# A change to a kernel

A Trainium2 kernel in Tile. Each change is traced through the code before it is run; then its result is given, and at the end why.

## The inputs

The reference program's inputs, by name, type and shape:

~~~text
L0_attn_a_x: float32 [8, 1024, 256]
L0_attn_a_delta_W: float32 [256, 256]
L0_attn_a_delta_b: float32 [256]
L0_attn_a_B_W: float32 [16, 256]
L0_attn_a_B_b: float32 [16]
L0_attn_a_C_W: float32 [16, 256]
L0_attn_a_C_b: float32 [16]
L0_attn_a_A_log: float32 [256, 16]
L0_attn_a_dt_bias: float32 [256]
L0_attn_a_tau: float32 [16]
L0_attn_a_Wi_W: float32 [16, 256]
L0_attn_a_Wi_b: float32 [16]
L0_attn_a_Wr_W: float32 [16, 16]
L0_attn_a_sel_W: float32 [256, 16]
L0_attn_a_sel_b: float32 [256]
L0_attn_a_h0: float32 [1, 16]
L0_attn_b_Wq: float32 [256, 256]
L0_attn_b_Wk: float32 [256, 256]
L0_attn_b_Wv: float32 [256, 256]
L0_attn_b_Wf: float32 [16, 256]
L0_attn_b_Wg1: float32 [16, 256]
L0_attn_b_Wg2: float32 [256, 16]
L0_attn_b_ln_w: float32 [256]
L0_attn_b_Wo: float32 [256, 256]
L0_ffn_Wr: float32 [256, 8]
L0_ffn_W1: float32 [8, 256, 1024]
L0_ffn_W2: float32 [8, 1024, 256]
~~~

## The kernel

This version passes the check below. Parts that the changes do not touch are left out, as marked.

~~~python
from contextlib import ExitStack
from itertools import chain
import concourse.bass as bass
import concourse.tile as tile
from concourse import mybir
from concourse.masks import make_identity
from concourse._compat import with_exitstack
F32 = mybir.dt.float32
F32R = mybir.dt.float32r
BF16 = mybir.dt.bfloat16
I32 = mybir.dt.int32
AF = mybir.ActivationFunctionType
ALU = mybir.AluOpType
AX = mybir.AxisListType
PSUM = bass.MemoryType.PSUM
DRAM = bass.MemoryType.DRAM
IOA = bass.IndirectOffsetOnAxis
P = 128
D = 256
L = 1024
NJ = L // P
NS = 16
# ... lines 23 to 25 left out
C_M, C_R, C_P, C_ID = 256, 257, 258, 259
EPS = 1e-5
BIG = 16384.0
def drain(gen):
    for _ in gen:
        pass
class Builder:
    def __init__(self, ctx, tc, aps, out):
        self.ctx, self.tc, self.nc = ctx, tc, tc.nc
        self.a = aps
        self.out = out
        self.x = aps["x"]
        self.NB = self.x.shape[0]
# ... lines 39 to 49 stand in the diff
        self.ident = T("ident", [P, P])
        make_identity(nc, self.ident)
        self.mhalf = T("mhalf", [P, NJ])
        nc.vector.memset(self.mhalf, -0.5)
        self.ones = T("ones", [P, P])
        nc.vector.memset(self.ones, 1.0)
        self.onesb = T("onesb", [P, P], BF16)
        nc.vector.memset(self.onesb, 1.0)
        self.trib = T("trib", [P, P], BF16)
        nc.vector.memset(self.trib, 1.0)
        nc.gpsimd.affine_select(
            self.trib, self.trib, pattern=[[1, P]], compare_op=ALU.is_ge,
            fill=0.0, base=0, channel_multiplier=-1,
# ... lines 63 to 67 left out
        nc.vector.tensor_scalar(self.tokbig, self.tokbig, BIG, None, ALU.add)
# ... lines 69 to 84 left out
        for i in range(2):
            self.disp.append(dr.tile([NE * self.CAP, RW], F32, name=f"disp{i}", tag=f"disp{i}"))
        self.x2 = dr.tile([self.NTOK, D], F32, name="x2", tag="x2")
        self.xres = dr.tile([self.NTOK, D], F32, name="xres", tag="xres")
        self.cdram = dr.tile([NB, NS, L], F32, name="cdram", tag="cdram")
# ... lines 90 to 101 left out
    def scatter(self, dst, nrows, idx, src, group):
        nc, tc = self.nc, self.tc
        s = nc.gpsimd.indirect_dma_start(
            dst, IOA(idx, 0), src, None, bounds_check=nrows - 1, oob_is_err=False
        )
        tc.declare_no_dep(s.ins, group=group, reason="each scatter writes rows of its own")
        tc.add_to_no_dep_group(group, s.ins)
    def ln_stats(self, pool, x3, tag, n=NJ):
        nc = self.nc
        st = pool.tile([P, n, 6], F32, name=f"st_{tag}", tag=f"st_{tag}")
        mv = pool.tile([P, n, 2], F32, name=f"mv_{tag}", tag=f"mv_{tag}")
        rs = pool.tile([P, n], F32, name=f"rs_{tag}", tag=f"rs_{tag}")
        nb = pool.tile([P, n], F32, name=f"nb_{tag}", tag=f"nb_{tag}")
        for j in range(n):
            nc.vector.bn_stats(st[:, j, :], x3[:, j, 0:D])
            if j % 4 == 3:
                yield
        for j in range(n):
            nc.vector.bn_aggr(mv[:, j, :], st[:, j, :])
        nc.vector.tensor_scalar(rs, mv[:, :, 1], EPS, None, ALU.add)
        nc.vector.tensor_scalar(nb, mv[:, :, 0], -1.0, None, ALU.mult)
        nc.gpsimd.tensor_tensor(rs, rs, self.mhalf[:, 0:n], ALU.pow)
        nc.gpsimd.tensor_tensor(nb, nb, rs, ALU.mult)
        yield
        return nb, rs
    def ssm_pools(self):
        tc = self.tc
        s = self.ssm_ctx = ExitStack()
        self.ssm_c = s.enter_context(tc.tile_pool(name="ssm_c", bufs=1))
        self.p1 = s.enter_context(tc.tile_pool(name="ssm_1", bufs=1))
        self.p2 = s.enter_context(tc.tile_pool(name="ssm_2", bufs=2))
        self.p3 = s.enter_context(tc.tile_pool(name="ssm_3", bufs=3))
        self.psu = s.enter_context(tc.tile_pool(name="ps_u", bufs=3, space=PSUM))
        self.psy = s.enter_context(tc.tile_pool(name="ps_y", bufs=1, space=PSUM))
        self.psm = s.enter_context(tc.tile_pool(name="ps_m", bufs=1, space=PSUM))
    def ssm_setup(self):
        nc, a = self.nc, self.a
# ... lines 139 to 163 stand in the diff
        self.mask = T("mask", [P, 2, NS])
        self.invA = T("invA", [P, 2, NS])
        nc.scalar.activation(amag, al, AF.Exp)
        nc.vector.tensor_scalar(self.negA, amag, -1.0, None, ALU.mult)
        nc.vector.tensor_scalar(self.mask, amag, 1e-6, None, ALU.is_lt)
        nc.vector.tensor_scalar(amag, amag, 1e-6, None, ALU.max)
        nc.vector.reciprocal(amag, amag)
        nc.vector.scalar_tensor_tensor(self.invA, self.mask, 1.0, amag, ALU.subtract, ALU.mult)
        self.dbias = T("dbias", [P, 2])
        nc.vector.tensor_tensor(self.dbias, db, dtb, ALU.add)
        self.diag = T("diag", [P, 2 * NS, P])
        mcnt = T("mcnt", [P, 1])
        nc.vector.tensor_reduce(mcnt, self.mask, AX.XY, ALU.add)
        mp = self.psm.tile([P, 512], F32, name="mp", tag="m")
        nc.tensor.matmul(mp[0:1, 0:1], mcnt, self.ones[:, 0:1], start=True, stop=True)
        self.mflag = T("mflag", [1, 1], I32)
        nc.vector.tensor_copy(self.mflag, mp[0:1, 0:1])
        rp = self.psm.tile([P, 512], F32, name="rp", tag="m")
        nc.tensor.matmul(rp[:NS, 0:1], wrT, self.h0, start=True, stop=True)
        self.cellb = T("cellb", [NS, 1])
        nc.vector.tensor_tensor(self.cellb, rp[:NS, 0:1], wib, ALU.add)
        nc.vector.tensor_scalar(self.cellb, self.cellb, 2.0, None, ALU.mult)
        self.rtau = T("rtau", [NS, 1])
        nc.vector.tensor_scalar(self.rtau, tau, 0.1, 10.0, ALU.max, ALU.min)
        nc.vector.reciprocal(self.rtau, self.rtau)
        nc.vector.tensor_scalar(self.rtau, self.rtau, 0.1, None, ALU.mult)
    def set_diag(self, col):
        for i in range(2 * NS):
# ... lines 192 to 229 stand in the diff
        cp = psm.tile([P, 512], F32, name=f"cp{b}", tag="m")
        for k in range(2):
            nc.tensor.matmul(cp[:NS, 0:1], self.wiT[:, k, :], gc[:, k : k + 1], start=(k == 0), stop=(k == 1))
        nh = p2.tile([NS, 1], F32, name=f"nh{b}", tag="nh")
        nc.scalar.activation(nh, cp[:NS, 0:1], AF.Exp, bias=self.cellb, scale=2.0)
        nc.vector.tensor_scalar(nh, nh, 1.0, None, ALU.add)
        nc.vector.reciprocal(nh, nh)
        nc.vector.tensor_scalar(nh, nh, -2.0, 1.0, ALU.mult, ALU.add)
        nc.vector.tensor_tensor(nh, nh, self.h0, ALU.subtract)
        nc.vector.scalar_tensor_tensor(nh, nh, self.rtau, self.h0, ALU.mult, ALU.add)
        yield
# ... lines 241 to 288 stand in the diff
                        start=(k == 0), stop=(k == 1),
# ... lines 290 to 299 stand in the diff
            nc.gpsimd.tensor_tensor(dl[:, e, :], dl[:, e, :], l1[:, e, :], ALU.add)
            nc.scalar.activation(l1[:, e, :], w[:, e, :], AF.Identity, bias=1.0)
            yield
# ... lines 303 to 312 stand in the diff
            for g in list(bg):
                if next(g, self) is self:
                    bg.remove(g)
        def ld_c(b, n):
            cbcs[b, n] = p3.tile([P, L], F32, name=f"cbc{b}_{n}", tag="cbc", bufs=4)
            nc.sync.dma_start(cbcs[b, n], self.cdram[b, n].partition_broadcast(P))
        def mk_u(b, n, js):
            S = SS[b]
            if (b, n) not in uts:
                uts[b, n] = p2.tile([P, NJ, D], F32, name=f"ut{b}_{n}", tag="ut")
            for j in js:
                nc.scalar.activation(
                    uts[b, n][:, j, :], S["xn"][:, j, :], AF.Copy, scale=S["bt"][:, j, n : n + 1]
                )
        def mk_a(b, n, dh):
            av = avs[b, n, dh] = p3.tile([P, L], F32, name=f"a{b}_{n}_{dh}", tag="av", bufs=4)
            nc.scalar.activation(av, SS[b]["dl"][:, dh, :], AF.Exp, scale=self.negA[:, dh, n : n + 1])
        def mk_t(b, n, dh, hf):
            u = us[b, n, dh, hf] = self.psu.tile([P, 512], F32, name=f"u{b}_{n}_{dh}_{hf}", tag="u")
            for q in range(4):
                nc.tensor.transpose(
                    u[:, q * P : (q + 1) * P], uts[b, n][:, hf * 4 + q, dh * P : (dh + 1) * P], self.ident
                )
        def mk_y(b, n, dh, hf):
            if (b, dh) not in ys:
                ys[b, dh] = self.psy.tile([P, L], F32, name=f"y{b}_{dh}", tag=f"y{dh}")
            c0 = hf * 512
            nc.tensor.matmul(
                ys[b, dh][:, c0 : c0 + 512], self.diag[:, dh * NS + n, :], hvs[b, n, dh][:, c0 : c0 + 512],
                start=(n == 0), stop=(n == NS - 1),
            )
            if hf == 1:
                del hvs[b, n, dh]
                if n == NS - 1:
                    S = SS[b]
                    if dh == 0:
                        S["yT"] = p1.tile([P, 2, L], F32, name=f"yT{b}", tag="w")
                    nc.scalar.activation(
                        S["yT"][:, dh, :], ys.pop((b, dh)), AF.Copy, scale=S["sel"][:, dh : dh + 1]
                    )
                    if dh == 1:
                        bg.append(finish(b, SS.pop(b)))
        def scan_half(b, n, dh, hf):
            av, hv, u = avs[b, n, dh], hvs[b, n, dh], us.pop((b, n, dh, hf))
            c0 = hf * 512
            if masked:
                nc.vector.tensor_tensor(u, SS[b]["dl"][:, dh, c0 : c0 + 512], u, ALU.mult)
            else:
                nc.vector.scalar_tensor_tensor(u, av[:, c0 : c0 + 512], -1.0, u, ALU.add, ALU.mult)
            nc.vector.tensor_tensor_scan(
# ... lines 363 to 371 stand in the diff
        mk_t(*units[0], 1)
        LAG = 4
        NU = len(units)
        for i in range(NU + LAG):
            if i < NU:
                b, n, dh = units[i]
                if n == 0 and dh == 0:
# ... lines 379 to 385 stand in the diff
                    ld_c(b + 1, 1)
                if i + 2 - dh < NU:
                    nx = units[i + 2 - dh]
                    mk_u(nx[0], nx[1], range(4 * dh, 4 * dh + 4))
                if i + 2 < NU:
                    mk_a(*units[i + 2])
            for hf in range(2):
                if i + 1 < NU:
                    mk_t(*units[i + 1], hf)
                if i >= LAG:
                    mk_y(*units[i - LAG], hf)
            if i < NU:
                hvs[b, n, dh] = p3.tile([P, L], F32, name=f"h{b}_{n}_{dh}", tag="hv", bufs=7)
                for hf in range(2):
                    scan_half(b, n, dh, hf)
                nc.gpsimd.tensor_tensor(hvs[b, n, dh], hvs[b, n, dh], cbcs[b, n], ALU.mult)
                avs.pop((b, n, dh))
# ... lines 403 to 405 left out
    def ssm_out(self, b, S, masked, then):
        nc = self.nc
        yT = S["yT"]
        rows = self.p2.tile([P, NJ, RW], F32, name=f"rows{b}", tag="rows")
        xres = self.xres[b * L : (b + 1) * L, :].rearrange("(j p) d -> p j d", p=P)
        nc.sync.dma_start(rows[:, :, 0:D], (self.x[b] if masked else self.xres[b * L : (b + 1) * L, :]).rearrange("(j p) d -> p j d", p=P))
        for q in range(4):
            tp = self.psm.tile([P, 512], F32, name=f"yt{b}_{q}", tag="m")
            for i in range(2):
                for dh in range(2):
                    j = 2 * q + i
                    nc.tensor.transpose(
                        tp[:, i * D + dh * P : i * D + (dh + 1) * P], yT[:, dh, j * P : (j + 1) * P], self.ident
                    )
            nc.vector.tensor_tensor(
                rows[:, 2 * q : 2 * q + 2, 0:D], tp.rearrange("p (i d) -> p i d", d=D),
                rows[:, 2 * q : 2 * q + 2, 0:D], ALU.add,
            )
            yield
        if masked:
            nc.sync.dma_start(xres, rows[:, :, 0:D])
        elif self.stop == "x1":
            nc.sync.dma_start(self.out[b * L : (b + 1) * L, :].rearrange("(j p) d -> p j d", p=P), rows[:, :, 0:D])
        if not masked:
            yield from self.router(b, rows, 0, self.x2, self.p2, self.psm, "m")
    def router(self, b, rows, i, dst, pool, psm, tag):
        nc = self.nc
        NT = NJ
        disp, base = self.disp[i], self.bases[i]
        nb, rs = yield from self.ln_stats(pool, rows, "r")
        eng = nc.vector if b == self.NB - 1 else nc.gpsimd
        lgs = pool.tile([P, NT, NE], F32, name=f"lgs{i}_{b}", tag="r_lgs")
        for qt in range(4):
            j0 = 2 * qt
            t = pool.tile([P, 2, D], F32, name=f"t{i}_{b}_{qt}", tag="rt", bufs=1)
            for q in range(2):
                j = j0 + q
                eng.tensor_scalar(
                    t[:, q, :], rows[:, j, 0:D], rs[:, j : j + 1], nb[:, j : j + 1], ALU.mult, ALU.add
                )
            yield
            tT = pool.tile([P, 2, 256], F32, name=f"tT{i}_{b}_{qt}", tag="rt2", bufs=1)
            tp = psm.tile([P, 512], F32, name=f"rtp{i}_{b}_{qt}", tag=tag)
            for k in range(2):
                for q in range(2):
                    nc.tensor.transpose(
                        tp[:, k * 256 + q * P : k * 256 + (q + 1) * P], t[:, q, k * P : (k + 1) * P], self.ident
                    )
            nc.scalar.copy(tT.rearrange("p k t -> p (k t)"), tp)
            eng.tensor_tensor(t, t, rows[:, j0 : j0 + 2, 0:D], ALU.add)
            nc.sync.dma_start(
                dst[b * L + j0 * P : b * L + (j0 + 2) * P, :].rearrange("(j p) d -> p j d", p=P), t
            )
            yield
            lg = psm.tile([P, 512], F32, name=f"lg{i}_{b}_{qt}", tag=tag)
# ... lines 461 to 466 left out
            nc.vector.tensor_copy(
                lgs[:, j0 : j0 + 2, :].rearrange("p j e -> p (j e)"), lg[:, 0 : 2 * NE]
            )
            yield
        def S(name, shape, dt=F32):
            return pool.tile(shape, dt, name=f"{name}{i}_{b}", tag=f"r_{name}")
        def bc(ap):
# ... lines 474 to 479 left out
        nc.vector.tensor_tensor(ex, lgs, bc(mx), ALU.subtract)
# ... lines 481 to 483 left out
        nc.vector.tensor_reduce(se, ex, AX.X, ALU.add)
# ... lines 485 to 487 left out
        nc.vector.tensor_tensor(sc, sc, bj(self.rank), ALU.mult)
        nc.vector.tensor_reduce(mx, sc, AX.X, ALU.max)
        oh = S("oh", [P, NT, NE])
        nc.vector.tensor_tensor(oh, sc, bc(mx), ALU.is_equal)
# ... lines 492 to 495 left out
        for j in range(NT):
            nc.vector.tensor_tensor(ohc[:, j + 1, :], ohc[:, j, :], ohb[:, j, :], ALU.add)
        yield
        pp = psm.tile([P, 512], F32, name=f"pp{i}_{b}", tag=tag)
# ... lines 500 to 504 left out
        nc.vector.tensor_tensor(pos, pp[:, 0:W].rearrange("p (j e) -> p j e", e=NE), bj(base), ALU.add)
        nc.vector.tensor_tensor(base, base, pp[:, W : W + NE], ALU.add)
        kp = S("kp", [P, NT, NE])
        nc.vector.tensor_tensor(kp, pos, bj(self.elim), ALU.is_lt)
        nc.vector.tensor_tensor(kp, kp, oh, ALU.mult)
        nc.vector.tensor_tensor(pos, pos, oh, ALU.mult)
        kept = S("kept", [P, NT])
        flat = S("flat", [P, NT])
        nc.vector.tensor_reduce(kept, kp, AX.X, ALU.add)
        nc.vector.tensor_reduce(flat, pos, AX.X, ALU.add)
        tb = self.tokbig[:, b * NT : (b + 1) * NT]
        nc.vector.tensor_tensor(flat, flat, tb, ALU.subtract)
        nc.vector.tensor_tensor(flat, flat, kept, ALU.mult)
        nc.vector.tensor_tensor(flat, flat, tb, ALU.add)
        ix = S("ix", [P, NT], I32)
        nc.vector.tensor_copy(ix, flat)
        nc.vector.tensor_copy(rows[:, :, C_M], nb)
        nc.vector.tensor_copy(rows[:, :, C_R], rs)
        nc.vector.tensor_copy(rows[:, :, C_ID].bitcast(I32), self.tok[:, b * NT : (b + 1) * NT])
        yield
        for j in range(NT):
            self.scatter(disp[:, :], NE * self.CAP, ix[:, j : j + 1], rows[:, j, :], f"disp{i}")
            if j % 2:
# ... lines 528 to 556 stand in the diff
        s = self.gla_ctx = ExitStack()
        cp = s.enter_context(tc.tile_pool(name="gla_c", bufs=1))
        self.g1 = s.enter_context(tc.tile_pool(name="gla_1", bufs=1))
        self.g2 = s.enter_context(tc.tile_pool(name="gla_2", bufs=2))
        self.pa = s.enter_context(tc.tile_pool(name="ps_a", bufs=2, space=PSUM))
        self.pc = s.enter_context(tc.tile_pool(name="ps_c", bufs=1, space=PSUM))
        def T(name, shape, dt=F32):
            return cp.tile(shape, dt, name=name, tag=name)
        def split(name, src, shape):
            hi, lo = T(name + "h", shape, F32R), T(name + "l", shape, F32R)
            nc.scalar.copy(hi, src)
            nc.vector.tensor_tensor(lo, src, hi.bitcast(F32), ALU.subtract)
            return hi, lo
        scr = self.g2.tile([P, NJ, RW], F32, name="scr", tag="gx", bufs=2).rearrange("p j c -> p (j c)")
# ... lines 571 to 575 left out
        raw = self.g2.tile([P, NJ, RW], F32, name="wqkvr", tag="gx", bufs=2)
# ... lines 577 to 596 left out
        nc.vector.tensor_scalar(raw, raw, 0.5, None, ALU.mult)
# ... lines 598 to 623 left out
        nc.vector.tensor_tensor(
            self.wg2[32:48, :], wg2r[32:48, :], wg2h[32:48, :].bitcast(F32), ALU.subtract
# ... lines 626 to 635 left out
        for i in range(2):
            nc.vector.tensor_reduce(self.par[:, i : i + 1], bd[:, i::2, 0], AX.X, ALU.add)
# ... lines 638 to 673 left out
        self.fdram = self.dr.tile([self.NB, 2, 64 * 3 * P], BF16, name="fdram", tag="fdram")
        self.adram = self.dr.tile([self.NB, 2, 64 * 3 * P], BF16, name="adram", tag="adram")
# ... lines 676 to 679 left out
        for k in range(2):
            nc.vector.tensor_scalar(wor[:, k, :], wor[:, k, :], lw[:, k : k + 1], None, ALU.mult)
# ... lines 682 to 687 left out
        nc.vector.tensor_tensor(
            self.wo, wor, cm[:, 0:D].unsqueeze(1).to_broadcast([P, 2, D]), ALU.subtract
# ... lines 690 to 700 left out
    def gla_load(self, b, S):
        xt = S["xt"] = self.g2.tile([P, NJ, RW], F32, name=f"gx{b}", tag="gx", bufs=2)
        self.nc.sync.dma_start(
            xt[:, :, 0:D], self.x2[b * L : (b + 1) * L, :].rearrange("(j p) d -> p j d", p=P)
        )
    def gla_pre(self, b, hf):
        t = self.gts[b, hf] = self.g1.tile([P, 4, D], F32, name=f"gt{b}_{hf}", tag="gt")
        r0 = b * L + hf * 512
        self.nc.sync.dma_start(t, self.x2[r0 : r0 + 512, :].rearrange("(j p) d -> p j d", p=P))
    def gla_prep(self, b, hf, S):
# ... lines 711 to 714 left out
        nb, rs = yield from self.ln_stats(g1, t, "g", 4)
        for q in range(4):
            nc.gpsimd.tensor_scalar(
                t[:, q, :], t[:, q, :], rs[:, q : q + 1], nb[:, q : q + 1], ALU.mult, ALU.add
# ... lines 719 to 721 left out
        for _ in range(self.lagp):
# ... lines 723 to 726 left out
        for k in range(2):
            tp = pa.tile([P, 512], F32, name=f"gtp{b}_{k}_{hf}", tag="a")
            for q in range(4):
                nc.tensor.transpose(tp[:, q * P : (q + 1) * P], t[:, q, k * P : (k + 1) * P], self.ident)
            nc.scalar.copy(th[:, k, :], tp)
            nc.vector.tensor_tensor(tl[:, k, :], tp, th[:, k, :].bitcast(F32), ALU.subtract)
            yield
        if (b, hf) != (self.NB - 1, 1):
# ... lines 735 to 746 left out
        nc.vector.tensor_tensor(g1T[64:80, :], fp[64:80, :], gh[64:80, :].bitcast(F32), ALU.subtract)
        yield
        yield
        zp = pa.tile([P, 512], F32, name=f"gz{b}_{hf}", tag="a")
        for q in range(4):
            nc.tensor.transpose(
                zp[:, q * 16 : (q + 1) * 16], fT[96:112, q * P : (q + 1) * P], self.ident[96:112, 96:112]
# ... lines 754 to 756 left out
        nc.vector.tensor_scalar(f, zp[:, 0:64], 0.0, None, ALU.min)
        nc.scalar.activation(w, zp[:, 0:64], AF.Abs)
        nc.scalar.activation(w, w, AF.Exp, scale=-1.0)
        H["f"], H["w"] = f, w
        yield
    def gla_cum(self, b, hf, H):
# ... lines 763 to 765 left out
        l1 = g1.tile([P, 64], F32, name=f"fl{b}_{hf}", tag="fl")
        nc.scalar.activation(l1, w, AF.Ln, bias=1.0)
        nc.vector.tensor_tensor(f, f, l1, ALU.subtract)
        nc.vector.tensor_scalar(l1, w, 1.0, -1.0, ALU.add, ALU.add)
        nc.vector.tensor_tensor(w, w, l1, ALU.subtract)
        nc.vector.tensor_tensor(f, f, w, ALU.subtract)
# ... lines 772 to 776 left out
    def silu(self, z, parts):
# ... lines 778 to 780 left out
        for out, r, cols in parts:
            nc.vector.scalar_tensor_tensor(out, th[r, cols], 1.0, z[r, cols], ALU.add, ALU.mult)
    def gla_proj(self, b, hf, S):
# ... lines 784 to 831 left out
        for pr in range(2):
            tp = pa.tile([P, 512], F32, name=f"kTp{b}_{hf}_{pr}", tag="a")
# ... lines 834 to 901 left out
    def phase_gla(self):
# ... lines 903 to 906 left out
        NB = self.NB
        SS = {0: {}}
        drain(self.gla_prep(0, 0, SS[0]))
        next(setup)
        self.gla_st(0, SS[0])
        drain(self.gla_proj(0, 0, SS[0]))
        units = [(b, hf, i) for b in range(NB) for hf in range(2) for i in range(8)]
        NU = len(units)
        Ws, Ps, sbs, kvs, ovs, its, ogs, prs = {}, {}, {}, {}, {}, {}, {}, {}
# ... lines 916 to 964 left out
            pt = Ps[n] = g2.tile([P, 512], F32, name=f"P{n}", tag="P")
# ... lines 966 to 975 left out
        def mk_sb(n):
            st = SS[units[n][0]]["st"]
            sb = sbs[n] = g2.tile([P, 2, P], F32, name=f"sb{n}", tag="sb", bufs=3)
            nc.vector.tensor_tensor(
                sb, st, self.bdmask.rearrange("p h v -> p (h v)").unsqueeze(1).to_broadcast([P, 2, P]), ALU.mult
            )
        def upd(n):
            b, hf, i = units[n]
            S = SS[b]
            st = S["st"]
            for blk in range(2):
                nc.vector.scalar_tensor_tensor(
                    st[:, blk], st[:, blk], S[hf]["dec"][:, blk, i : i + 1], kvs[n // 2][:, blk, i % 2, :],
                    ALU.mult, ALU.add,
# ... lines 990 to 992 left out
        def mk_i(n):
            b, hf, i = units[n]
# ... lines 995 to 998 left out
            for blk in range(2):
                nc.tensor.matmul(
                    its[n // 2][:, blk, c, :], sb[:, blk], SS[b][hf]["qt"][:, blk, i * 64 : (i + 1) * 64],
                    start=True, stop=True,
                )
        def mk_o(n):
            b, hf, i = units[n]
            H, q, c = SS[b][hf], i // 2, i % 2
# ... lines 1007 to 1019 left out
            it = g2.tile([P, 2, 2, 64], F32, name=f"is{n}", tag="is", bufs=1)
# ... lines 1021 to 1025 left out
            nc.vector.tensor_tensor(o, o, it, ALU.add)
            og = ogs[n // 2] = g2.tile([P, 2, P], F32, name=f"og{n}", tag="og", bufs=4)
            nc.vector.scalar_tensor_tensor(
                og, H["gate"][:, :, q * P : (q + 1) * P], 1.0, o.rearrange("p k c t -> p k (c t)"), ALU.add, ALU.mult
            )
        def mk_st(m):
# ... lines 1032 to 1037 left out
            st6, mv, rs = prs[m // 2]
            og = ogs[m]
            tp = pa.tile([P, 512], F32, name=f"otp{m}", tag="a")
            for k in range(2):
                nc.tensor.transpose(tp[:, k * P : (k + 1) * P], og[:, k, :], self.ident)
            nc.vector.bn_stats(st6[:, m % 2, :], tp[:, 0:D])
            if m % 2:
                for q in range(2):
                    nc.vector.bn_aggr(mv[:, q, :], st6[:, q, :])
                nc.vector.tensor_scalar(rs, mv[:, :, 1], 4.0 * EPS, None, ALU.add)
                nc.gpsimd.tensor_tensor(rs, rs, self.mhalf[:, 0:2], ALU.pow)
        def mk_w(m):
            b, j = m // NJ, m % NJ
            rs = prs[m // 2][2]
# ... lines 1052 to 1055 left out
            xt = SS[b]["xt"]
            nc.vector.scalar_tensor_tensor(
                xt[:, j, 0:D], yp[:, 0:D], rs[:, m % 2 : m % 2 + 1], xt[:, j, 0:D], ALU.mult, ALU.add
            )
            if j == NJ - 1:
                if self.stop == "x3":
                    nc.sync.dma_start(
                        self.out[b * L : (b + 1) * L, :].rearrange("(j p) d -> p j d", p=P), xt[:, :, 0:D]
                    )
                todo.append((b, xt))
        def chain_b(b):
            yield from self.gla_prep(b, 1, SS[b])
            yield from self.gla_proj(b, 1, SS[b])
            if b + 1 < NB:
                SS[b + 1] = {}
                yield from self.gla_prep(b + 1, 0, SS[b + 1])
                self.gla_st(b + 1, SS[b + 1])
                while cur[0] < 16 * b + 8:
                    yield
                yield from self.gla_proj(b + 1, 0, SS[b + 1])
        next(setup)
        self.gla_load(0, SS[0])
# ... lines 1078 to 1085 left out
        for n in range(NU + 4):
            if n < NU:
                b, hf, i = units[n]
                cur[0] = n
                if hf == 0 and i == 0:
                    if b:
                        self.gla_load(b, SS[b])
# ... lines 1093 to 1121 left out
        if self.stop != "x3":
            drain(self.router(b, xt, 1, self.out, self.g1, pa, "a"))
# ... lines 1124 to 1129 left out
    def phase_moe(self, i, dst):
        nc, tc, a = self.nc, self.tc, self.a
        with ExitStack() as s:
            wp = s.enter_context(tc.tile_pool(name=f"moe_w{i}", bufs=2))
            p2 = s.enter_context(tc.tile_pool(name=f"moe_2{i}", bufs=2))
            pst = s.enter_context(tc.tile_pool(name=f"moe_pt{i}", bufs=2, space=PSUM))
            ps1 = s.enter_context(tc.tile_pool(name=f"moe_p1{i}", bufs=3, space=PSUM))
            ps2 = s.enter_context(tc.tile_pool(name=f"moe_p2{i}", bufs=3, space=PSUM))
# ... lines 1138 to 1144 left out
            def weights(e):
                W = {}
                for nm, src, shp in (
                    ("w1", a["W1"][e].rearrange("(k p) f -> p k f", p=P), [P, 2, DFF]),
                    ("w2", a["W2"][e].rearrange("(c p) d -> p c d", p=P), [P, 8, D]),
                ):
                    raw = wp.tile(shp, F32, name=f"{nm}raw{i}_{e}", tag=f"{nm}raw")
                    nc.sync.dma_start(raw, src)
# ... lines 1153 to 1155 left out
                    nc.gpsimd.tensor_tensor(lo, raw, hi.bitcast(F32), ALU.subtract)
                    W[nm] = (hi, lo)
                return W
            def slots(e, g0, ng):
                r0 = e * self.CAP + g0 * P
                rows = p2.tile([P, 4, RW], F32, name=f"sl{i}_{e}_{g0}", tag="sl", bufs=3)
# ... lines 1162 to 1164 left out
                t = p2.tile([P, 4, D], F32, name=f"st{i}_{e}_{g0}", tag="st")
                for q in range(ng):
                    nc.gpsimd.tensor_scalar(
                        t[:, q, :], rows[:, q, 0:D], rows[:, q, C_R : C_R + 1], rows[:, q, C_M : C_M + 1],
                        ALU.mult, ALU.add,
                    )
                N = ng * P
                xh = p2.tile([P, 2, 512], F32R, name=f"xh{i}_{e}_{g0}", tag="xh")
                xl = p2.tile([P, 2, 512], F32R, name=f"xl{i}_{e}_{g0}", tag="xl")
                for k in range(2):
                    tp = pst.tile([P, 512], F32, name=f"mt{i}_{e}_{g0}_{k}", tag="mt")
                    for q in range(ng):
                        nc.tensor.transpose(tp[:, q * P : (q + 1) * P], t[:, q, k * P : (k + 1) * P], self.ident)
                    nc.scalar.copy(xh[:, k, 0:N], tp[:, 0:N])
                    nc.vector.tensor_tensor(xl[:, k, 0:N], tp[:, 0:N], xh[:, k, 0:N].bitcast(F32), ALU.subtract)
                return rows, xh, xl
            def up(e, g0, ng, W, X):
                N = ng * P
                rows, xh, xl = X
                hh = p2.tile([P, 8, 512], F32R, name=f"hh{i}_{e}_{g0}", tag="hh")
                hl = p2.tile([P, 8, 512], F32R, name=f"hl{i}_{e}_{g0}", tag="hl")
                wh, wl = W["w1"]
                for f in range(8):
# ... lines 1188 to 1196 left out
                    nc.scalar.activation(hh[:, f, 0:N], pt[:, 0:N], AF.Relu)
                    nc.vector.scalar_tensor_tensor(
                        hl[:, f, 0:N], pt[:, 0:N], 0.0, hh[:, f, 0:N].bitcast(F32), ALU.max, ALU.subtract
                    )
                return hh, hl
            def down(e, g0, ng, W, X, H):
# ... lines 1203 to 1205 left out
                res = p2.tile([P, 4, D], F32, name=f"res{i}_{e}_{g0}", tag="res")
                for q in range(ng):
# ... lines 1208 to 1215 left out
                    nc.vector.scalar_tensor_tensor(
                        res[:, q, :], pt, rows[:, q, C_P : C_P + 1], rows[:, q, 0:D], ALU.mult, ALU.add
                    )
                    self.scatter(
                        dst, self.NTOK, rows[:, q, C_ID : C_ID + 1].bitcast(I32), res[:, q, :], f"comb{i}"
                    )
            work = [(e, g0, ng) for e in range(NE) for g0, ng in groups]
            W = {0: weights(0)}
            X = slots(*work[0])
            for n, (e, g0, ng) in enumerate(work):
                H = up(e, g0, ng, W[e], X)
                if g0 == 0 and e + 1 < NE:
                    W[e + 1] = weights(e + 1)
                Xn = slots(*work[n + 1]) if n + 1 < len(work) else None
                down(e, g0, ng, W[e], X, H)
                X = Xn
@with_exitstack
# ... lines 1233 to 1239 stand in the diff
    if stop == "x2":
        K.phase_moe(0, K.x2[:, :])
        tc.nc.sync.dma_start(out, K.x2[:, :])
        return
    K.phase_moe(0, K.x2[:, :])
    K.phase_gla()
    if stop == "x3":
        return
    K.phase_moe(1, out)
def layout(inputs):
    import numpy as np
    def A(n):
        return np.asarray(inputs[n])
    r = {
        "x": A("L0_attn_a_x"),
        "A_log": A("L0_attn_a_A_log"),
        "WiT": A("L0_attn_a_Wi_W").T,
        "selT": A("L0_attn_a_sel_W").T,
        "dWT": A("L0_attn_a_delta_W").T,
        "BCWT": np.concatenate([A("L0_attn_a_B_W").T, A("L0_attn_a_C_W").T], axis=1),
        "WrecT": A("L0_attn_a_Wr_W").T,
        "sel_b": A("L0_attn_a_sel_b"),
        "delta_b": A("L0_attn_a_delta_b"),
        "dt_bias": A("L0_attn_a_dt_bias"),
        "B_b": A("L0_attn_a_B_b"),
        "C_b": A("L0_attn_a_C_b"),
        "Wi_b": A("L0_attn_a_Wi_b"),
        "tau": A("L0_attn_a_tau"),
        "h0": A("L0_attn_a_h0"),
# ... lines 1269 to 1279 left out
def kernel(**inputs):
    import numpy as np
    import concourse.bacc as bacc
    from concourse.bass_utils import run_bass_kernel_spmd
    arrays = {f"in_{k}": v for k, v in layout(inputs).items()}
    nc = bacc.Bacc("TRN2", target_bir_lowering=False, num_devices=1)
    aps = {
        k[3:]: nc.dram_tensor(k, v.shape, mybir.dt.from_np(v.dtype), kind="ExternalInput").ap()
        for k, v in arrays.items()
    }
    nb = arrays["in_x"].shape[0]
    out = nc.dram_tensor("out", [nb * L, D], F32, kind="ExternalOutput").ap()
# ... lines 1292 to 1294 left out
    return np.asarray(r.results[0]["out"]).reshape(nb, L, D)
~~~

## The check

Each version is built for the chip and then run in the instruction-level simulator with its race detector on. The run must end, and the outputs must be finite and agree with the reference within bounds. A version can fail by a data race, a semaphore race, a deadlock, NaN or inf, wrong values, a read of memory that it has not written, or a refusal by the build. The simulator fills memory that was never written with NaN and refuses most reads of bytes that still belong to an earlier tile. Tile gives a tile its slot at its first write; tiles of one tag take their slots in the order in which the code first writes them, while other ready work may be reordered; a deadlock over slots is found when the kernel is built.

## Change 1, to the kernel above

~~~diff
--- before.py
+++ after.py
@@ -39,11 +39,13 @@
         self.NTOK = self.NB * L
         self.CAP = int(1.25 * self.NTOK / NE)
         assert self.CAP % P == 0
+    def pools(self):
+        tc, ctx = self.tc, self.ctx
+        self.c = ctx.enter_context(tc.tile_pool(name="const", bufs=1))
+        self.dr = ctx.enter_context(tc.tile_pool(name="dram", bufs=1, space=DRAM))
     def setup(self):
-        nc, tc, ctx, a = self.nc, self.tc, self.ctx, self.a
-        NB = self.NB
-        c = self.c = ctx.enter_context(tc.tile_pool(name="const", bufs=1))
-        dr = self.dr = ctx.enter_context(tc.tile_pool(name="dram", bufs=1, space=DRAM))
+        nc, a = self.nc, self.a
+        NB, c, dr = self.NB, self.c, self.dr
         def T(name, shape, dt=F32):
             return c.tile(shape, dt, name=name, tag=name)
         self.T = T
@@ -139,25 +141,25 @@
         cp = self.ssm_c
         def T(name, shape, dt=F32):
             return cp.tile(shape, dt, name=name, tag=name)
-        def load(name, ap, shape):
+        def load(name, ap, shape, eng=nc.sync):
             t = T(name, shape)
-            nc.sync.dma_start(t, ap)
+            eng.dma_start(t, ap)
             return t
-        al = load("al", a["A_log"].rearrange("(k p) n -> p k n", p=P), [P, 2, NS])
+        al = load("al", a["A_log"].rearrange("(k p) n -> p k n", p=P), [P, 2, NS], nc.scalar)
+        wrT = load("wrT", a["WrecT"], [NS, NS], nc.scalar)
+        self.h0 = load("h0", a["h0"].rearrange("o n -> n o"), [NS, 1], nc.scalar)
+        wib = load("wib", a["Wi_b"].rearrange("(n o) -> n o", o=1), [NS, 1])
+        tau = load("tau", a["tau"].rearrange("(n o) -> n o", o=1), [NS, 1])
         self.wiT = load("wiT", a["WiT"].rearrange("(k p) n -> p k n", p=P), [P, 2, NS])
-        self.selT = load("selT", a["selT"], [NS, D])
+        self.selT = load("selT", a["selT"], [NS, D], nc.scalar)
+        selb = load("selb", a["sel_b"].rearrange("(k p) -> p k", p=P), [P, 2], nc.scalar)
         self.dwT = load("dwT", a["dWT"].rearrange("(k p) e -> p k e", p=P), [P, 2, D])
-        self.bcT = load("bcT", a["BCWT"].rearrange("(k p) n -> p k n", p=P), [P, 2, 2 * NS])
-        wrT = load("wrT", a["WrecT"], [NS, NS])
-        selb = load("selb", a["sel_b"].rearrange("(k p) -> p k", p=P), [P, 2])
         db = load("db", a["delta_b"].rearrange("(k p) -> p k", p=P), [P, 2])
         dtb = load("dtb", a["dt_bias"].rearrange("(k p) -> p k", p=P), [P, 2])
+        self.bcT = load("bcT", a["BCWT"].rearrange("(k p) n -> p k n", p=P), [P, 2, 2 * NS], nc.scalar)
         self.bcb = T("bcb", [2 * NS, 1])
-        nc.sync.dma_start(self.bcb[0:NS, :], a["B_b"].rearrange("(n o) -> n o", o=1))
-        nc.sync.dma_start(self.bcb[NS : 2 * NS, :], a["C_b"].rearrange("(n o) -> n o", o=1))
-        wib = load("wib", a["Wi_b"].rearrange("(n o) -> n o", o=1), [NS, 1])
-        tau = load("tau", a["tau"].rearrange("(n o) -> n o", o=1), [NS, 1])
-        self.h0 = load("h0", a["h0"].rearrange("o n -> n o"), [NS, 1])
+        nc.scalar.dma_start(self.bcb[0:NS, :], a["B_b"].rearrange("(n o) -> n o", o=1))
+        nc.scalar.dma_start(self.bcb[NS : 2 * NS, :], a["C_b"].rearrange("(n o) -> n o", o=1))
         self.selb = selb
         amag = T("amag", [P, 2, NS])
         self.negA = T("negA", [P, 2, NS])
@@ -192,38 +194,46 @@
             self.nc.vector.tensor_scalar(
                 self.diag[:, i, :], self.ident, col[:, i // NS, i % NS : i % NS + 1], None, ALU.mult
             )
-    def load_x(self, b, S):
-        xn = S["xn"] = self.p2.tile([P, NJ, D], F32, name=f"xn{b}", tag="xn")
+    def own(self, S, key, shape, b):
+        if key not in S:
+            S[key] = self.p2.tile(shape, F32, name=f"{key}{b}", tag=key)
+        return S[key]
+    def load_x(self, b, S, alone=False):
+        xn = self.own(S, "xn", [P, NJ, D], b)
         src = self.x[b].rearrange("(j p) d -> p j d", p=P)
         for h in range(2):
-            self.nc.sync.dma_start(xn[:, 4 * h : 4 * h + 4, :], src[:, 4 * h : 4 * h + 4, :])
+            eng = self.nc.scalar if alone and h else self.nc.sync
+            eng.dma_start(xn[:, 4 * h : 4 * h + 4, :], src[:, 4 * h : 4 * h + 4, :])
     def prelude(self, b, S, alone=False):
         nc = self.nc
         p1, p2, psm = self.p1, self.p2, self.psm
-        if "xn" not in S:
+        if "xn" not in S or "again" in S:
             self.load_x(b, S)
         xn = S["xn"]
-        nb, rs = yield from self.ln_stats(p2, xn, "a")
-        eng = nc.vector if alone else nc.gpsimd
-        for j in range(NJ):
-            eng.tensor_scalar(
-                xn[:, j, :], xn[:, j, :], rs[:, j : j + 1], nb[:, j : j + 1], ALU.mult, ALU.add
-            )
-            if j % 2:
-                yield
         xnT = p1.tile([P, 2, L], F32, name=f"xnT{b}", tag="xnT")
         ga = p2.tile([P, 2, 2], F32, name=f"ga{b}", tag="ga")
-        for k in range(2):
-            for hf in range(2):
-                tp = psm.tile([P, 512], F32, name=f"tp{b}_{k}_{hf}", tag="m")
-                for q in range(4):
-                    nc.tensor.transpose(
-                        tp[:, q * P : (q + 1) * P], xn[:, hf * 4 + q, k * P : (k + 1) * P], self.ident
+        for j0, nj in ((0, 4), (4, 4)) if alone else ((0, NJ),):
+            nb, rs = yield from self.ln_stats(p2, xn[:, j0 : j0 + nj, :], "r" if j0 else "a", nj)
+            for j in range(nj):
+                xj, rj, nj_ = xn[:, j0 + j, :], rs[:, j : j + 1], nb[:, j : j + 1]
+                if alone and j == 1:
+                    nc.scalar.activation(xj, xj, AF.Identity, bias=nj_, scale=rj)
+                else:
+                    eng = nc.vector if alone and j != 3 else nc.gpsimd
+                    eng.tensor_scalar(xj, xj, rj, nj_, ALU.mult, ALU.add)
+                if j % 2:
+                    yield
+            for hf in range(j0 // 4, (j0 + nj) // 4):
+                for k in range(2):
+                    tp = psm.tile([P, 512], F32, name=f"tp{b}_{k}_{hf}", tag="m")
+                    for q in range(4):
+                        nc.tensor.transpose(
+                            tp[:, q * P : (q + 1) * P], xn[:, hf * 4 + q, k * P : (k + 1) * P], self.ident
+                        )
+                    nc.scalar.activation(
+                        xnT[:, k, hf * 512 : (hf + 1) * 512], tp, AF.Copy, accum_out=ga[:, k, hf : hf + 1]
                     )
-                nc.scalar.activation(
-                    xnT[:, k, hf * 512 : (hf + 1) * 512], tp, AF.Copy, accum_out=ga[:, k, hf : hf + 1]
-                )
-                yield
+                    yield
         gc = p2.tile([P, 2], F32, name=f"gc{b}", tag="gc")
         nc.vector.tensor_tensor(gc, ga[:, :, 0], ga[:, :, 1], ALU.add)
         nc.vector.tensor_scalar(gc, gc, 1.0 / L, None, ALU.mult)
@@ -241,48 +251,47 @@
         sp = psm.tile([P, 512], F32, name=f"sp{b}", tag="m")
         for k in range(2):
             nc.tensor.matmul(sp[:, k : k + 1], self.selT[:, k * P : (k + 1) * P], nh, start=True, stop=True)
-        sel = p2.tile([P, 2], F32, name=f"sel{b}", tag="sel")
+        sel = self.own(S, "sel", [P, 2], b)
         nc.vector.tensor_tensor(sel, sp[:, 0:2], self.selb, ALU.add)
         nc.scalar.activation(sel, sel, AF.Exp, scale=-1.0)
         nc.vector.tensor_scalar(sel, sel, 1.0, None, ALU.add)
         nc.vector.reciprocal(sel, sel)
-        S["sel"] = sel
         yield
         dw = p1.tile([P, 2, D], F32, name=f"dw{b}", tag="dw")
         bc = p1.tile([P, 2, 2 * NS], F32, name=f"bc{b}", tag="bc")
         for k in range(2):
             nc.vector.tensor_scalar(dw[:, k, :], self.dwT[:, k, :], sel[:, k : k + 1], None, ALU.mult)
             nc.vector.tensor_scalar(bc[:, k, :], self.bcT[:, k, :], sel[:, k : k + 1], None, ALU.mult)
-        cT = p1.tile([2 * NS, L], F32, name=f"cT{b}", tag="cT")
-        for hf in range(2):
-            cps = psm.tile([P, 512], F32, name=f"cps{b}_{hf}", tag="m")
-            for k in range(2):
-                nc.tensor.matmul(
-                    cps[: 2 * NS, :], bc[:, k, :], xnT[:, k, hf * 512 : (hf + 1) * 512],
-                    start=(k == 0), stop=(k == 1),
-                )
-            nc.scalar.activation(
-                cT[:, hf * 512 : (hf + 1) * 512], cps[: 2 * NS, :], AF.Identity, bias=self.bcb
-            )
-            yield
-        nc.sync.dma_start(self.cdram[b], cT[NS:, :])
-        bp = psm.tile([P, 512], F32, name=f"bp{b}", tag="m")
-        for j in range(NJ):
-            nc.tensor.transpose(
-                bp[:, j * NS : (j + 1) * NS], cT[0:NS, j * P : (j + 1) * P], self.ident[0:NS, 0:NS]
-            )
-        bt = p2.tile([P, NJ, NS], F32, name=f"bt{b}", tag="bt")
-        nc.vector.tensor_copy(bt, bp[:, 0 : NJ * NS].rearrange("p (j n) -> p j n", n=NS))
-        S["bt"] = bt
-        yield
-        dl = p2.tile([P, 2, L], F32, name=f"dl{b}", tag="dl")
-        S["dl"] = dl
+        dl = self.own(S, "dl", [P, 2, L], b)
         w = p1.tile([P, 2, L], F32, name=f"w{b}", tag="w")
         l1 = p1.tile([P, 2, L], F32, name=f"l1{b}", tag="l1")
-        for e in range(2):
+        def bc_rows():
+            cT = p1.tile([2 * NS, L], F32, name=f"cT{b}", tag="cT")
+            for hf in range(2):
+                cps = psm.tile([P, 512], F32, name=f"cps{b}_{hf}", tag="m")
+                for k in range(2):
+                    nc.tensor.matmul(
+                        cps[: 2 * NS, :], bc[:, k, :], xnT[:, k, hf * 512 : (hf + 1) * 512],
+                        start=(k == 0), stop=(k == 1),
+                    )
+                nc.scalar.activation(
+                    cT[:, hf * 512 : (hf + 1) * 512], cps[: 2 * NS, :], AF.Identity, bias=self.bcb
+                )
+                yield
+            nc.sync.dma_start(self.cdram[b], cT[NS:, :])
+            bp = psm.tile([P, 512], F32, name=f"bp{b}", tag="m")
+            for j in range(NJ):
+                nc.tensor.transpose(
+                    bp[:, j * NS : (j + 1) * NS], cT[0:NS, j * P : (j + 1) * P], self.ident[0:NS, 0:NS]
+                )
+            bt = self.own(S, "bt", [P, NJ, NS], b)
+            nc.vector.tensor_copy(bt, bp[:, 0 : NJ * NS].rearrange("p (j n) -> p j n", n=NS))
+            yield
+        def z_rows(e):
             db = self.dbias[:, e : e + 1]
             for hf in range(2):
-                zp = psm.tile([P, 512], F32, name=f"zp{b}_{e}_{hf}", tag="m")
+                pool, tag = (self.psu, "u") if alone else (psm, "m")
+                zp = pool.tile([P, 512], F32, name=f"zp{b}_{e}_{hf}", tag=tag)
                 for k in range(2):
                     nc.tensor.matmul(
                         zp, dw[:, k, e * P : (e + 1) * P], xnT[:, k, hf * 512 : (hf + 1) * 512],
@@ -290,10 +299,28 @@
                     )
                 cols = slice(hf * 512, (hf + 1) * 512)
                 nc.scalar.activation(w[:, e, cols], zp, AF.Abs, bias=db)
-                nc.scalar.activation(dl[:, e, cols], zp, AF.Relu, bias=db)
+                if alone:
+                    nc.vector.tensor_scalar(dl[:, e, cols], zp, db, 0.0, ALU.add, ALU.max)
+                else:
+                    nc.scalar.activation(dl[:, e, cols], zp, AF.Relu, bias=db)
                 yield
             nc.scalar.activation(w[:, e, :], w[:, e, :], AF.Exp, scale=-1.0)
             yield
+        if alone:
+            yield from z_rows(0)
+            yield from bc_rows()
+            yield from z_rows(1)
+            for e in range(2):
+                nc.scalar.activation(l1[:, e, :], w[:, e, :], AF.Ln, bias=1.0)
+                c = self.p3.tile([P, L], F32, name=f"c{b}_{e}", tag="hv", bufs=7)
+                nc.vector.tensor_scalar(c, w[:, e, :], 1.0, None, ALU.add)
+                nc.vector.scalar_tensor_tensor(c, c, 1.0, w[:, e, :], ALU.subtract, ALU.subtract)
+                nc.vector.tensor_tensor(dl[:, e, :], dl[:, e, :], l1[:, e, :], ALU.add)
+                nc.vector.tensor_tensor(dl[:, e, :], dl[:, e, :], c, ALU.subtract)
+            return
+        yield from bc_rows()
+        for e in range(2):
+            yield from z_rows(e)
         nc.scalar.activation(l1, w, AF.Ln, bias=1.0)
         yield
         for e in range(2):
@@ -303,10 +330,11 @@
             nc.vector.scalar_tensor_tensor(w[:, e, :], l1[:, e, :], 1.0, w[:, e, :], ALU.subtract, ALU.subtract)
             nc.gpsimd.tensor_tensor(dl[:, e, :], dl[:, e, :], w[:, e, :], ALU.subtract)
             yield
-    def ssm_run(self, masked, spawn, finish, SS):
+    def ssm_run(self, masked, batches, spawn, finish, SS):
         nc = self.nc
         p1, p2, p3 = self.p1, self.p2, self.p3
-        units = [(b, n, dh) for b in range(self.NB) for n in range(NS) for dh in range(2)]
+        units = [(b, n, dh) for b in batches for n in range(NS) for dh in range(2)]
+        b0, b1 = batches[0], batches[-1]
         bg = []
         cbcs, uts, avs, us, hvs, ys = {}, {}, {}, {}, {}, {}
         def tick():
@@ -363,9 +391,9 @@
                 hv[:, c0 : c0 + 512], av[:, c0 : c0 + 512], u,
                 0.0 if hf == 0 else hv[:, 511:512], ALU.mult, ALU.add,
             )
-        ld_c(0, 0)
-        ld_c(0, 1)
-        mk_u(0, 0, range(NJ))
+        ld_c(b0, 0)
+        ld_c(b0, 1)
+        mk_u(b0, 0, range(NJ))
         mk_a(*units[0])
         mk_a(*units[1])
         mk_t(*units[0], 0)
@@ -379,7 +407,7 @@
                     spawn(b, bg, SS)
                 if dh == 0 and n + 2 < NS:
                     ld_c(b, n + 2)
-                if dh == 0 and n == NS - 1 and b + 1 < self.NB:
+                if dh == 0 and n == NS - 1 and b < b1:
                     while bg:
                         tick()
                     ld_c(b + 1, 0)
@@ -528,29 +556,31 @@
                 yield
     def phase_ssm(self):
         nc, tc = self.nc, self.tc
-        self.ssm_pools()
-        self.ssm_setup()
         flag = nc.values_load(self.mflag[0:1, 0:1], min_val=0, max_val=D * NS)
-        def run(masked, SS):
+        def run(masked, batches, SS):
             def spawn(b, bg, SS):
-                if b == 0 and not masked:
+                if masked:
+                    return
+                if b == 0:
                     bg.append(self.init_all())
                 if b + 1 < self.NB:
                     SS[b + 1] = {}
                     bg.append(self.prelude(b + 1, SS[b + 1]))
-            self.ssm_run(masked, spawn, lambda b, S: self.ssm_out(b, S, masked, None), SS)
+            self.ssm_run(masked, batches, spawn, lambda b, S: self.ssm_out(b, S, masked, None), SS)
+        drain(self.prelude(0, self.S0, alone=True))
+        self.set_diag(self.invA)
         with tc.If(flag > 0) as cond:
             self.set_diag(self.mask)
-            SS = {0: {}}
-            drain(self.prelude(0, SS[0]))
-            run(True, SS)
+            for b in range(self.NB):
+                S = dict(self.S0, again=True)
+                drain(self.prelude(b, S))
+                run(True, [b], {b: S})
+            drain(self.prelude(0, dict(self.S0, again=True)))
+            self.set_diag(self.invA)
         with cond.Else():
             for b in range(self.NB):
                 nc.scalar.dma_start(self.xres[b * L : (b + 1) * L, :], self.x[b])
-        S0 = {}
-        drain(self.prelude(0, S0, alone=True))
-        self.set_diag(self.invA)
-        run(False, {0: S0})
+        run(False, list(range(self.NB)), {0: self.S0})
         self.ssm_ctx.close()
     def gla_setup(self):
         nc, tc, a = self.nc, self.tc, self.a
@@ -1233,7 +1263,12 @@
 def hybrid_block(ctx, tc, aps, out, stop=None):
     K = Builder(ctx, tc, aps, out)
     K.stop = stop
+    K.pools()
+    K.ssm_pools()
+    K.S0 = {}
+    K.load_x(0, K.S0, alone=True)
     K.setup()
+    K.ssm_setup()
     K.phase_ssm()
     if stop == "x1":
         return
~~~

### Trace

1. Hunks in order.
- `pools()` split from `setup()`: `const` and `dram` pools open first.
- `ssm_setup`: loads reordered, several moved to the ACT queue.
- `own()` and `load_x`: `xn`, `sel`, `dl`, `bt` (pool `p2`, bufs=2) are reused when `S` holds them; with `alone`, half of `xn` loads from ACT.
- `prelude` norm: with `alone`, two passes of 4 rows with stat tags "a" and "r"; one row of each pass on ScalarE.
- `bc_rows` and `z_rows`: with `alone`, `zp` goes to `psu` tag "u", `dl` is written by VectorE, and tiles `c` use `p3` tag "hv".
- `ssm_run` takes `batches`, `b0`, `b1`.
- `phase_ssm`: the alone prelude and `set_diag(invA)` move before the `If`; the `If` body reuses the tiles of `S0`.
- `hybrid_block`: `pools`, `ssm_pools`, `load_x`, `setup`, `ssm_setup`, `phase_ssm`.

2. Pool order. Before: const, dram, ssm pools. After: the same. `setup()` now allocates const tiles after the ssm pools are entered, and addresses come at scheduling time. `load_x` uses `self.p2` and `self.x`, both set by then. `mflag` is written in `ssm_setup`, before `values_load`.

3. DMA queues. The moved loads are plain fp32 copies with no cast. The Trainium skill, "DMA: Bandwidth & Descriptors", gives plain copies to SP or ACT alike. The two `xn` halves write rows 0:4 and 4:8, which are disjoint. Completion is not ordered between them, but each reader depends on its own half through Tile's tracking.

4. Alone norm. `"xn" in S0` and no "again", so `xn` is not reloaded. Pass (0,4): `ln_stats(p2, xn[:,0:4,:], "a", 4)` reads `x3[:, j, 0:D]` for j=0..3, yields at j=3, uses `mhalf[:, 0:4]`. j=0 and j=2 go to VectorE, j=3 to GpSimd (SBUF only). j=1 goes to ScalarE: `Identity(rs*x + nb)` with two `[P,1]` SBUF pointers, the same formula as `x*rs + nb`. `hf in range(0,1)` writes `ga[:,0,0]` and `ga[:,1,0]`. Pass (4,4): tag "r", rows 4..7, `range(1,2)` writes `ga[:,k,1]`. All four `ga` entries exist before `gc`. The name `nj_` does not shadow `nj`. Not alone: (0,8), `range(0,2)`, the old work with the loops swapped.

5. Tag "r" sharing. `st_r`, `mv_r`, `rs_r`, `nb_r` in `p2` are the router's tags, sized for n=8. The prelude's tiles are smaller and dead after row 7, before the `If`. No growth and no held slot.

6. `z_rows` alone. `zp` [P,512] fp32 is one bank in tag "u" (3 slots), the same shape as `u`. The matmul group has `start=(k == 0)`. ScalarE (`Abs`) and VectorE (`tensor_scalar`) now both read `zp`. Is that a bank collision? The Trainium skill, "PSUM — Partial Sum Buffer", counts two engines reading one bank × quadrant as a collision. Both reads are on one Tile tensor outside any critical section, and Tile serializes a same-bank pair of two engines within a tensor. The VectorE op has one PSUM tensor input, an SBUF pointer `db` and the immediate 0.0: `max(zp+db, 0)` equals the Relu. The four `zp` tiles each have two readers that need no "u" slot. PSUM stays at 3 + 4 + 1 = 8 banks.

7. Softplus alone. `l1 = Ln(1+w)`, `c = ((w+1) - 1) - w`, `dl = dl + l1 - c`. The old path forms `l1 = w+1`, `w = (l1-1)-w`, `dl -= w`: identical. `z_rows(0)` and `z_rows(1)` both finish `Exp` in program order before the loop. Tag "hv" has `bufs=7` and shape [P,L], matching `hvs`. Both `c` tiles die before the `If`. `bc_rows` between them needs `bc` and `xnT`, written earlier, and single-slot "m" tiles each read straight after their write.

8. Reads across the `If`. `S0` holds `xn0`, `sel0`, `dl0`, `bt0`, written before the branch and read after it. Each occupies one of two slots. Inside the branch `dict(self.S0, again=True)` makes `own()` return those same tiles, so these four tags allocate nothing there and cannot wait on a slot. `ssm_run` adds `S["yT"]` and pops `SS` on the copy only; `S0` stays clean. `cdram[0]` and `diag` are also written before the branch.

9. Branch not taken. The `Else` body copies `x[b]` into `xres` and touches no `S0` tile. `run(False, [0..NB-1], {0: S0})` starts with `ld_c(0,0)`, `ld_c(0,1)` from `cdram[0]`, `mk_u` from `xn0` and `bt0`, `mk_a` from `dl0`; `diag` holds `invA`. At i=0 `spawn` starts `prelude(1, {})`, which allocates `xn1`, `sel1`, `dl1`, `bt1` in the second slots. `prelude(2)` starts at i=32 and needs batch 0's slots: `xn0` and `bt0` are last read by `mk_u` at i=29, `dl0` by `mk_a` at i=29, `sel0` at i=35 in `mk_y`. That reader is ScalarE and waits on the matmuls of batch 0, the same pattern as before the change. `b < b1` with b1 = NB−1 equals the old condition.

10. Branch taken. For each b: `again` reloads `x[b]` into `xn0`, which Tile orders after the previous batch's readers. `run(True,[b])` has 32 units, `b < b1` is false, `spawn` returns at once. At i=35 (NU+LAG−1) `mk_y` of the last unit appends `finish`. The lines that drain `bg` after the loop are left out. They had to drain the last batch before, and no printed line changes that. `ssm_out` masked writes `xres` rows of b. Tag "w" (one slot): `w{b}` dies at the prelude's end, `yT{b}` follows, `w{b+1}` follows the `ssm_out` transposes, so the chain is linear. After the loop `prelude(0, again)` restores the four tiles and `cdram[0]`, and `set_diag(invA)` restores `diag`. Both arms leave the same state for the final run.

11. Allocation across the branch boundary. Tags "xnT", "w", "l1", "cT", "dw", "bc" (one slot) and "m", "u" now have a tile before the `If` and further tiles inside it. Each earlier tile's last reader stands before the `If`, in the alone prelude or in `ssm_setup`, so its release depends on nothing inside the branch. `init_all` is still spawned once, in the unmasked run. Tile names such as `xnT0` already repeated between the branch and the main run; they now occur three times. How the builder treats releases at an `If` boundary, the Trainium skill does not say.

12. Space. No new tag and no larger shape in SBUF or PSUM.

13. Weighing. No printed line yields a certain fault: every new read has a writer under the same tile, and both arms leave `S0`, `cdram[0]` and `diag` in the same state for the final run. The riskiest new access is the VectorE read of PSUM `zp` beside the ScalarE `Abs`, closed by `zp = pool.tile([P, 512], F32, ...)` being a single tracked tile. Second are the tiles living across the `If`, closed for slots by `if key not in S` in `own()`. The remaining risk is a build-time slot deadlock or refusal at the branch boundary. The forecast is a pass.

Verdict before the run: it passes the check (chance of passing: 66 in 100).

### Result

The version passed the check.

## Why change 1 passed

A near version deadlocked:

~~~text
DeadlockException: Deadlock detected!
Tile ohc0_2_12606 (needed by I-12607, InstMemset from kernel.py::522) is waiting for a slot of tag 'r_ohc' of pool 'ssm_2' (bufs=2); all of that tag's slots are held by ohc0_0_10286, ohc0_1_11446.
Tile xn0_429 (needed by I-396, BassTileConditionalBlock from kernel.py::571) is waiting for a slot of tag 'xn' of pool 'ssm_2' (bufs=2); only 1 of that tag's slots is held (by xn0_81), but this control-flow block can't start until as many are free as its body uses.
If the tiles on a line above must be live at the same time, raise bufs= for their tag or give some of them another tag.
  line 1325, in kernel: with tile.TileContext(nc) as tc:
~~~

From that version to this one (the hunks that bear on the fault; one other is left out):

~~~diff
--- before.py
+++ after.py
@@ -195,6 +195,10 @@
                 self.diag[:, i, :], self.ident, col[:, i // NS, i % NS : i % NS + 1], None, ALU.mult
             )
+    def own(self, S, key, shape, b):
+        if key not in S:
+            S[key] = self.p2.tile(shape, F32, name=f"{key}{b}", tag=key)
+        return S[key]
     def load_x(self, b, S, alone=False):
-        xn = S["xn"] = self.p2.tile([P, NJ, D], F32, name=f"xn{b}", tag="xn")
+        xn = self.own(S, "xn", [P, NJ, D], b)
         src = self.x[b].rearrange("(j p) d -> p j d", p=P)
         for h in range(2):
@@ -204,5 +208,5 @@
         nc = self.nc
         p1, p2, psm = self.p1, self.p2, self.psm
-        if "xn" not in S:
+        if "xn" not in S or "again" in S:
             self.load_x(b, S)
         xn = S["xn"]
@@ -248,10 +252,9 @@
         for k in range(2):
             nc.tensor.matmul(sp[:, k : k + 1], self.selT[:, k * P : (k + 1) * P], nh, start=True, stop=True)
-        sel = p2.tile([P, 2], F32, name=f"sel{b}", tag="sel")
+        sel = self.own(S, "sel", [P, 2], b)
         nc.vector.tensor_tensor(sel, sp[:, 0:2], self.selb, ALU.add)
         nc.scalar.activation(sel, sel, AF.Exp, scale=-1.0)
         nc.vector.tensor_scalar(sel, sel, 1.0, None, ALU.add)
         nc.vector.reciprocal(sel, sel)
-        S["sel"] = sel
         yield
         dw = p1.tile([P, 2, D], F32, name=f"dw{b}", tag="dw")
@@ -260,6 +263,5 @@
             nc.vector.tensor_scalar(dw[:, k, :], self.dwT[:, k, :], sel[:, k : k + 1], None, ALU.mult)
             nc.vector.tensor_scalar(bc[:, k, :], self.bcT[:, k, :], sel[:, k : k + 1], None, ALU.mult)
-        dl = p2.tile([P, 2, L], F32, name=f"dl{b}", tag="dl")
-        S["dl"] = dl
+        dl = self.own(S, "dl", [P, 2, L], b)
         w = p1.tile([P, 2, L], F32, name=f"w{b}", tag="w")
         l1 = p1.tile([P, 2, L], F32, name=f"l1{b}", tag="l1")
@@ -283,7 +285,6 @@
                     bp[:, j * NS : (j + 1) * NS], cT[0:NS, j * P : (j + 1) * P], self.ident[0:NS, 0:NS]
                 )
-            bt = p2.tile([P, NJ, NS], F32, name=f"bt{b}", tag="bt")
+            bt = self.own(S, "bt", [P, NJ, NS], b)
             nc.vector.tensor_copy(bt, bp[:, 0 : NJ * NS].rearrange("p (j n) -> p j n", n=NS))
-            S["bt"] = bt
             yield
         def z_rows(e):
@@ -572,7 +573,8 @@
             self.set_diag(self.mask)
             for b in range(self.NB):
-                S = {}
+                S = dict(self.S0, again=True)
                 drain(self.prelude(b, S))
                 run(True, [b], {b: S})
+            drain(self.prelude(0, dict(self.S0, again=True)))
             self.set_diag(self.invA)
         with cond.Else():
~~~

The weak spot is `tc.If(flag > 0)`. The change moves `drain(self.prelude(0, self.S0, alone=True))` ahead of it. So `xn`, `sel`, `dl` and `bt` of batch 0 each hold one of two `ssm_2` slots across the branch, and the final `run(False, ...)` reads them afterwards.

The deciding rule comes from the message, not from a skill page: a control-flow block "can't start until as many are free as its body uses". In the near version the body set `S = {}` and allocated fresh `xn` tiles per batch. `xn0_81` held one slot and one was free, so the body needed both. `xn0_81` is released only after readers that follow the block, which closes the cycle. The `r_ohc` line is likely downstream of that stall. Before the change, the prelude of batch 0 stood after the branch, so no `xn` tile lived across it.

Here `S = dict(self.S0, again=True)` and `if key not in S` in `own()` make the body allocate nothing under those four tags. The message names only `xn`; the other three would likely block the same way (not run). The condition `or "again" in S` reloads `x[b]` into the shared tile, and the closing `prelude(0, dict(self.S0, again=True))` restores batch 0. No message shows that the passing run took the branch.

The trace in hindsight. Step 8 decided it: "these four tags allocate nothing there and cannot wait on a slot". Step 13 placed that risk second, behind `zp`; the near run failed at the branch.

Step 11 left the rule at the `If` boundary open. The message supplies it, and the clean build settles that tiles released before the block do not stop it.

Step 10 rested on left-out lines that drain `bg`, and its restore of batch 0 is unconfirmed unless the branch ran. Step 6 rested on Tile serializing the two reads of `zp`; the simulator pass settles nothing about the chip there.

To carry over. When a change makes a tile live across `tc.If`, count per tag the slots held at entry and the slots the body would allocate, against `bufs`. If the body reuses the outer tile instead, check that it rewrites the contents that the code after the block expects.
